# Pool-side pacing instruction ahead of each gathered row fetch

A Trainium2 kernel in raw Bass, reviewed for correctness before it was run.

## The reference

~~~python
import numpy as np
import jax
import jax.numpy as jnp
def _softmax(x, axis=-1):
    return jax.nn.softmax(x, axis=axis)
def _gelu(x):
    return jax.nn.gelu(x, approximate=True)
def _silu(x):
    return jax.nn.silu(x)
def _sigmoid(x):
    return jax.nn.sigmoid(x)
def _layernorm(x, axis=-1, eps=1e-05):
    m = jnp.mean(x, axis=axis, keepdims=True)
    v = jnp.var(x, axis=axis, keepdims=True)
    return (x - m) / jnp.sqrt(v + eps)
def _scatter_add(tgt, idx, src, axis=0):
    return tgt.at[idx].add(src)
def _segment_sum(src, seg, n):
    return jax.ops.segment_sum(src, seg, n)
kernel_name = 'mk_vit_tower_d1_tok_img1024_r4_a1c985'
def setup_inputs(seed: int=0):
    np.random.seed(seed)
    _w = jnp.asarray
    def _rec_inputs():
        import jax
        import jax.numpy as jnp
        _rk = jax.random.key(seed)
        x = -0.00016672 + 0.999947 * jax.random.normal(jax.random.fold_in(_rk, 1), (64, 3, 224, 224), jnp.float32)
        return x
    x = _rec_inputs()
    def _L0_tok_setup():
        import jax, jax.numpy as jnp
        import numpy as np
        PATCH = 16
        D_MODEL = 256
        def patchify(imgs, p):
            n, c, H, W = imgs.shape
            h, w = (H // p, W // p)
            x = imgs.reshape(n, c, h, p, w, p)
            x = jnp.einsum('nchpwq->nhwpqc', x)
            return x.reshape(n, h * w, p * p * c)
        key = jax.random.key(seed)
        k1, k2, k3 = jax.random.split(key, 3)
        val = jax.random.normal(k1, (64, 3, 96, 96), dtype=jnp.float32)
        in_dim = PATCH * PATCH * 3
        bound = 1.0 / np.sqrt(in_dim)
        W = jax.random.uniform(k2, (D_MODEL, in_dim), dtype=jnp.float32, minval=-bound, maxval=bound)
        b = jax.random.uniform(k3, (D_MODEL,), dtype=jnp.float32, minval=-bound, maxval=bound)
        return {'val': val, 'W': W, 'b': b}
    _L0_tok_all = _L0_tok_setup()
    _L0_tok_in = {k: v for k, v in _L0_tok_all.items() if k in ('W', 'b')}
    del _L0_tok_all
    def _L0_attn_setup():
        import jax, jax.numpy as jnp
        import numpy as np
        import math
        S = 128
        EPS = 1e-05
        def _rope_seq(x):
            B, L, two, s = x.shape
            half = s // 2
            pos = jnp.arange(L, dtype=jnp.float32)[:, None]
            inv_freq = 10000.0 ** (jnp.arange(half, dtype=jnp.float32) / half)
            sinusoid = pos[..., None] * inv_freq[None, None, :]
            sin = jnp.sin(sinusoid)
            cos = jnp.cos(sinusoid)
            x1, x2 = jnp.split(x, 2, axis=-1)
            return jnp.concatenate([x1 * cos - x2 * sin, x2 * cos + x1 * sin], axis=-1)
        key = jax.random.key(seed)
        ks = jax.random.split(key, 8)
        B, L, D = (8, 256, 256)
        E = 2 * D
        x = jax.random.normal(ks[0], (B, L, D), dtype=jnp.float32)
        g = jnp.ones((1,), dtype=jnp.float32)
        uv_w = jax.random.normal(ks[1], (2 * E + S, D), dtype=jnp.float32) * 0.02
        gamma = jax.random.uniform(ks[2], (2, S), dtype=jnp.float32)
        beta = jax.random.uniform(ks[3], (2, S), dtype=jnp.float32)
        w_rel = jax.random.uniform(ks[4], (2 * L - 1,), dtype=jnp.float32)
        o_w = jax.random.normal(ks[5], (D, E), dtype=jnp.float32) * 0.02
        res_scale = jnp.ones((D,), dtype=jnp.float32)
        return {'x': x, 'g': g, 'uv_w': uv_w, 'gamma': gamma, 'beta': beta, 'w_rel': w_rel, 'o_w': o_w, 'res_scale': res_scale}
    _L0_attn_all = _L0_attn_setup()
    _L0_attn_in = {k: v for k, v in _L0_attn_all.items() if k in ('g', 'uv_w', 'gamma', 'beta', 'w_rel', 'o_w', 'res_scale')}
    del _L0_attn_all
    def _L0_ffn_setup():
        import jax, jax.numpy as jnp
        import numpy as np
        DIM = 256
        DEPTH = 7
        PAR = 8
        N_NODES = 2 ** (DEPTH + 1) - 1
        WIDTH = PAR * N_NODES
        key = jax.random.key(seed)
        k1, k2, k3, k4 = jax.random.split(key, 4)
        init_k = float(np.sqrt(1.0 / DIM))
        init_k2 = float(np.sqrt(1.0 / ((DEPTH + 1) * PAR)))
        oldx = jax.random.normal(k1, (4, 512, DIM), dtype=jnp.float32)
        W_in = jax.random.uniform(k2, (WIDTH, DIM), jnp.float32, -init_k, init_k)
        b_in = jax.random.uniform(k3, (WIDTH,), jnp.float32, -init_k, init_k)
        W_out = jax.random.uniform(k4, (DIM, WIDTH), jnp.float32, -init_k2, init_k2)
        return {'oldx': oldx, 'W_in': W_in, 'b_in': b_in, 'W_out': W_out}
    _L0_ffn_all = _L0_ffn_setup()
    _L0_ffn_in = {k: v for k, v in _L0_ffn_all.items() if k in ('W_in', 'b_in', 'W_out')}
    del _L0_ffn_all
    return {'x': x, 'L0_tok_W': _L0_tok_in['W'], 'L0_tok_b': _L0_tok_in['b'], 'L0_attn_g': _L0_attn_in['g'], 'L0_attn_uv_w': _L0_attn_in['uv_w'], 'L0_attn_gamma': _L0_attn_in['gamma'], 'L0_attn_beta': _L0_attn_in['beta'], 'L0_attn_w_rel': _L0_attn_in['w_rel'], 'L0_attn_o_w': _L0_attn_in['o_w'], 'L0_attn_res_scale': _L0_attn_in['res_scale'], 'L0_ffn_W_in': _L0_ffn_in['W_in'], 'L0_ffn_b_in': _L0_ffn_in['b_in'], 'L0_ffn_W_out': _L0_ffn_in['W_out']}
def reference(x, L0_tok_W, L0_tok_b, L0_attn_g, L0_attn_uv_w, L0_attn_gamma, L0_attn_beta, L0_attn_w_rel, L0_attn_o_w, L0_attn_res_scale, L0_ffn_W_in, L0_ffn_b_in, L0_ffn_W_out):
    import jax
    import jax.numpy as jnp
    def _L0_tok_ref(val, W, b):
        import jax, jax.numpy as jnp
        import numpy as np
        PATCH = 16
        D_MODEL = 256
        def patchify(imgs, p):
            n, c, H, W = imgs.shape
            h, w = (H // p, W // p)
            x = imgs.reshape(n, c, h, p, w, p)
            x = jnp.einsum('nchpwq->nhwpqc', x)
            return x.reshape(n, h * w, p * p * c)
        patches = patchify(val, PATCH)
        return jnp.einsum('nld,md->nlm', patches, W) + b
    def _L0_attn_ref(x, g, uv_w, gamma, beta, w_rel, o_w, res_scale):
        import jax, jax.numpy as jnp
        import numpy as np
        import math
        S = 128
        EPS = 1e-05
        def _rope_seq(x):
            B, L, two, s = x.shape
            half = s // 2
            pos = jnp.arange(L, dtype=jnp.float32)[:, None]
            inv_freq = 10000.0 ** (jnp.arange(half, dtype=jnp.float32) / half)
            sinusoid = pos[..., None] * inv_freq[None, None, :]
            sin = jnp.sin(sinusoid)
            cos = jnp.cos(sinusoid)
            x1, x2 = jnp.split(x, 2, axis=-1)
            return jnp.concatenate([x1 * cos - x2 * sin, x2 * cos + x1 * sin], axis=-1)
        B, L, D = x.shape
        E = (uv_w.shape[0] - S) // 2
        sqrt_s = math.sqrt(S)
        norm = jnp.linalg.norm(x, axis=-1, keepdims=True) * D ** (-0.5)
        xn = x / jnp.maximum(norm, EPS) * g
        uv = jax.nn.silu(xn @ uv_w.T)
        u = uv[..., :E]
        v = uv[..., E:2 * E]
        base = uv[..., 2 * E:]
        base = base[:, :, None, :] * gamma[None, None] + beta
        base = _rope_seq(base)
        q = base[:, :, 0]
        k = base[:, :, 1]
        qk = jnp.einsum('bis,bjs->bij', q, k)
        idx = jnp.arange(L)[None, :] - jnp.arange(L)[:, None] + (L - 1)
        qk = qk + w_rel[idx][None]
        kernel = jnp.square(jax.nn.relu(qk / sqrt_s))
        out = u * jnp.einsum('bij,bje->bie', kernel, v)
        out = out @ o_w.T
        return x * res_scale + out
    def _L0_ffn_ref(oldx, W_in, b_in, W_out):
        import jax, jax.numpy as jnp
        import numpy as np
        DIM = 256
        DEPTH = 7
        PAR = 8
        N_NODES = 2 ** (DEPTH + 1) - 1
        WIDTH = PAR * N_NODES
        x = oldx.reshape(-1, DIM)
        B = x.shape[0]
        logits = x @ W_in.T + b_in
        decisions = (logits > 0).astype(jnp.int32).reshape(B, PAR, N_NODES)
        acts = jax.nn.silu(logits).reshape(B, PAR, N_NODES)
        current = jnp.zeros((B, PAR), dtype=jnp.int32)
        dmap = jax.nn.one_hot(current, N_NODES, dtype=acts.dtype)
        for d in range(DEPTH):
            cur_platform = 2 ** d - 1
            next_platform = 2 ** (d + 1) - 1
            moves = jnp.take_along_axis(decisions, current[..., None], axis=2)[..., 0]
            current = (current - cur_platform) * 2 + moves + next_platform
            dmap = dmap + jax.nn.one_hot(current, N_NODES, dtype=acts.dtype)
        masked = acts * jax.lax.stop_gradient(dmap)
        out = masked.reshape(B, WIDTH) @ W_out.T
        return out.reshape(oldx.shape)
    h = _L0_tok_ref(x, L0_tok_W, L0_tok_b)
    h = h + _L0_attn_ref(_layernorm(h, axis=-1), L0_attn_g, L0_attn_uv_w, L0_attn_gamma, L0_attn_beta, L0_attn_w_rel, L0_attn_o_w, L0_attn_res_scale)
    h = h + _L0_ffn_ref(_layernorm(h, axis=-1), L0_ffn_W_in, L0_ffn_b_in, L0_ffn_W_out)
    return h
_drawn_inputs = setup_inputs
def setup_inputs(seed=0):
    import zlib
    import numpy as np
    out = dict(_drawn_inputs(seed))
    spreads = {'L0_attn_res_scale': (1.0, 0.6)}
    factors = {'L0_attn_gamma': 7.087,
     'L0_attn_beta': 2.798,
     'L0_attn_w_rel': 26.382,
     'L0_ffn_W_in': 3.163,
     'L0_ffn_b_in': 8.0,
     'L0_ffn_W_out': 3.163}
    for name, (base, spread) in spreads.items():
        noise = np.random.default_rng([zlib.crc32(name.encode()), seed]).standard_normal(out[name].shape)
        drawn = base * np.exp(spread * noise) if base else spread * noise
        out[name] = jnp.asarray(drawn.astype(out[name].dtype))
    for name, factor in factors.items():
        out[name] = (out[name] * factor).astype(out[name].dtype)
    return out
~~~

## The kernel before

This version passed the check below.

Parts that the change does not touch are left out, as marked.

~~~python
from contextlib import ExitStack
import numpy as np
import concourse.bass as bass
from concourse import mybir
ALU = mybir.AluOpType
ACT = mybir.ActivationFunctionType
AXIS = mybir.AxisListType
F32 = mybir.dt.float32
F32R = mybir.dt.float32r
BF16 = mybir.dt.bfloat16
U32 = mybir.dt.uint32
P = 128
IMAGES, CHANNELS, SIDE, PATCH = 64, 3, 224, 16
GRID = SIDE // PATCH
L = GRID * GRID
PAIR = 2
T = PAIR * L
UNITS = IMAGES // PAIR
HALF = L // 2
GROUPS = T // HALF
PATCH_DIM = PATCH * PATCH * CHANNELS
XC = PATCH_DIM // P
D = 256
DC = D // P
S = 128
E = 512
EC = E // P
TREES, DEPTH = 8, 7
NODES = 2 ** (DEPTH + 1) - 1
INNER = 2 ** DEPTH - 1
ABOVE = 16
VISITED = (0.5 - ABOVE, -0.5)
LN_EPS = 1e-5
NORM_EPS = 1e-5
XRING = 3
UV = 2 * E + S
LATE, LATE_RING = 512, 2
O_PIECES = 2
GATHERED = 4
DENSE = TREES - GATHERED
PIECES = O_PIECES + GATHERED + 2 * DENSE
ROW_IN, ROW = D + 1, 2 * D + 1
ROW_SLOTS = 8
def halves(t):
    return 1 if t < GATHERED else 2
def halves_before(t):
    return sum(halves(n) for n in range(t))
HALVES = halves_before(TREES)
def gathered_before(t):
    return min(t, GATHERED)
LEAF_RUNS = tuple((2 ** d - 1, 2 ** (DEPTH - 1 - d) - 1, 2 ** (DEPTH - d), 2 ** d)
                  for d in range(DEPTH)) + ((INNER, INNER, 1, 1),)
LATE_PARTS = (1,) * O_PIECES + (2,) * GATHERED + (1 + len(LEAF_RUNS), 1) * DENSE
LATE_LOADS = (1,) * O_PIECES + (2,) * GATHERED + (1, 1 + len(LEAF_RUNS)) * DENSE
CONST_DMAS = 2
LATE_EARLY = 6
LATE_SPLITS = (((0, 1), (2,), (3,), (4,), (5,)), ((6,), (7,), (8, 9), (10, 11), (12, 13)))
RAW_ROW_DMAS = 2 * GATHERED
TABLE_DMAS = 3 + len(LEAF_RUNS)
MOMENT_STEPS = (11, 7)
BANK = 512
BANK_V = (1, 0, 1, 0)
BANK_U = (1, 0, 1, 0)
BANK_QK = (1, 0)
BANK_MIX = (1, 0) * (EC // 2)
BANK_O = (1, 0)
COL_TOK_B = 0
COL_GAMMA = COL_TOK_B + DC
COL_BETA = COL_GAMMA + 2
COL_GAMMA_SW = COL_BETA + 2
COL_BETA_SW = COL_GAMMA_SW + 2
COL_RES = COL_BETA_SW + 2
COL_G = COL_RES + DC
COL_B_IN = COL_G + GROUPS
COLS = COL_B_IN + 2 * TREES
def vit_tower(nc, x, cols, tok_w, uv_w, o_w, in_w, out_w, rel, rope, anc, ident_in, out):
    ctx = ExitStack()
    with ctx:
        def sb(name, shape, dt):
            return ctx.enter_context(nc.sbuf_tensor(name, shape, dt))
        def sem(name):
            return ctx.enter_context(nc.semaphore(name))
        col = sb("col", [P, COLS], F32)
        leaf_col = sb("leaf_col", [P, 2 * TREES], F32)
        ident = sb("ident", [P, P], F32)
        rel_bias = sb("rel_bias", [HALF, 2, L], F32)
        rope_t = sb("rope_t", [P, 2, L], F32)
        toward = sb("toward", [P, P], BF16)
        minus_half = sb("minus_half", [HALF, 2 * GROUPS], F32)
        tok_hi = sb("tok_hi", [P, XC, D], F32R)
        tok_lo = sb("tok_lo", [P, XC, D], F32R)
        uv_hi = sb("uv_hi", [P, DC, 2 * E + S], F32R)
        uv_lo = sb("uv_lo", [P, DC, 2 * E + S], F32R)
        o_hi = sb("o_hi", [P, EC, D], F32R)
        o_lo = sb("o_lo", [P, EC, D], F32R)
        in_hi = sb("in_hi", [P, HALVES, DC, P], F32R)
        in_lo = sb("in_lo", [P, HALVES, DC, P], F32R)
        outw_hi = sb("outw_hi", [P, HALVES, D], F32R)
        outw_lo = sb("outw_lo", [P, HALVES, D], F32R)
        steps = sb("steps", [P, 1], F32)
        leaf_steps = sb("leaf_steps", [P, 1], BF16)
        late_raw = sb("late_raw", [P, LATE], F32)
        x_raw = sb("x_raw", [P, XRING, T], F32)
        x_hi = sb("x_hi", [P, XRING, T], F32R)
        x_lo = sb("x_lo", [P, XRING, T], F32R)
        hT = sb("hT", [P, DC, T], F32)
        h_kept = sb("h_kept", [P, DC, T], F32)
        out_stage = sb("out_stage", [P, DC, T], F32)
        tok_major = sb("tok_major", [P, 2 * GROUPS * D], F32)
        stats = sb("stats", [HALF, GROUPS, 6], F32)
        moments = sb("moments", [HALF, 6, GROUPS], F32)
        variance = sb("variance", [HALF, 3, GROUPS], F32)
        to_root = sb("to_root", [HALF, 2 * GROUPS], F32)
        inv_root = sb("inv_root", [HALF, 2 * GROUPS], F32)
        xn_scale = sb("xn_scale", [HALF, GROUPS], F32)
        shift = sb("shift", [HALF, GROUPS], F32)
        xn = sb("xn", [P, 2, DC, T], F32R)
        ffn_x = sb("ffn_x", [P, 2, DC, T], F32R)
        bases = sb("bases", [P, 2, T], F32)
        leaf_x = sb("leaf_x", [P, GROUPS * ROW_IN], F32)
        leaf_rows = sb("leaf_rows", [P, ROW_SLOTS, ROW], F32)
        leaf_at = sb("leaf_at", [HALF, GATHERED, GROUPS], U32)
        held = sb("held", [HALF, 1], F32)
        leaf_logit = sb("leaf_logit", [HALF, GATHERED, GROUPS], F32)
        leaf_act = sb("leaf_act", [HALF, GATHERED, GROUPS], F32)
        qk = sb("qk", [P, 2, 2, T], F32R)
        u = sb("u", [P, EC * T], F32)
        v_full = sb("v_full", [HALF, 2, E], F32)
        v_hi = sb("v_hi", [HALF, GROUPS, E], F32R)
        v_lo = sb("v_lo", [HALF, GROUPS, E], F32R)
        kern_parts = sb("kern_parts", [HALF, PAIR, 2, 2, L], F32R)
        decide = sb("decide", [P, 2, T], BF16)
        taken = sb("taken", [P, T], BF16)
        hid = sb("hid", [P, 2 * 2 * T], F32)
        hid_hi = sb("hid_hi", [P, 2, 2, T], F32R)
        hid_lo = sb("hid_lo", [P, 2, 2, T], F32R)
        mix_hi = xn[:, :, :, :].rearrange("p a c t -> p (a c) t")
        mix_lo = qk[:, :, :, :].rearrange("p a c t -> p (a c) t")
        base, base_sw = bases[:, 0], bases[:, 1]
        kern = bases[0:HALF, :, :].rearrange("p m (j l) -> p m j l", j=2)
        normed2 = leaf_x[0:HALF, :].rearrange("p (g d) -> p g d", g=GROUPS)
        leaf_in_raw = [(leaf_x if t < 4 else hid)[:, t % 4 * D:(t % 4 + 1) * D].rearrange("p (m n) -> p m n", m=DC)
                       for t in range(GATHERED)]
        table = nc.dram_tensor("leaf_table", (GATHERED * P, ROW), F32, kind="Internal").ap()
        u_t = u[:, :].rearrange("p (e t) -> p e t", e=EC)
        hid_t = hid[:, :].rearrange("p (s b t) -> p s b t", s=2, b=2)
        normed = tok_major[0:HALF, 0:GROUPS * D].rearrange("p (g d) -> p g d", g=GROUPS)
        xn_tm = tok_major[0:HALF, GROUPS * D:].rearrange("p (g d) -> p g d", g=GROUPS)
        rot = [tok_major[:, n * T:(n + 1) * T] for n in range(4)]
        tok_raw = tok_major[:, 0:XC * D].rearrange("p (k d) -> p k d", k=XC)
        uv_raw = [(0, slice(0, UV), u[:, 0:UV]), (1, slice(0, UV // 2), h_kept[:, :, 0:UV // 4]),
                  (1, slice(UV // 2, UV), out_stage[:, :, 0:UV // 4])]
        toward_raw = u[:, UV:UV + 2 * P].rearrange("p (b n) -> p b n", b=2)
        late = [(o_w[:, n * 2:n * 2 + 2], o_hi[:, n * 2:n * 2 + 2], o_lo[:, n * 2:n * 2 + 2])
                for n in range(O_PIECES)]
        for t in range(GATHERED):
            late.append((None, None, None))
        for t in range(GATHERED, TREES):
            at = halves_before(t)
            late += [(in_w[:, t], in_hi[:, at:at + 2], in_lo[:, at:at + 2]),
                     (out_w[:, t], outw_hi[:, at:at + 2], outw_lo[:, at:at + 2])]
        out_acc = ctx.enter_context(nc.psum_tensor("out_acc", [P, DC, BANK], F32))
        hid_ps = ctx.enter_context(nc.psum_tensor("hid_ps", [P, 2, 2, BANK], F32))
        front = ctx.enter_context(nc.psum_tensor("front", [P, 2, BANK], F32))
        def turned(bank):
            return front[0:HALF, bank].rearrange("p (g d) -> p g d", g=2)
        const_in, tables_in = sem("const_in"), sem("tables_in")
        tok_w_in = [sem(f"tok_w{n}_in") for n in range(XC // 2)]
        uv_w_in = [sem(f"uv_w{n}_in") for n in range(3)]
        late_in = [sem(f"late{n}_in") for n in range(LATE_RING)]
        front_w_hi, front_w_lo = sem("front_w_hi"), sem("front_w_lo")
        late_hi, late_lo = sem("late_hi"), sem("late_lo")
        raw_rows_in, rows_turned, rows_built = sem("raw_rows_in"), sem("rows_turned"), sem("rows_built")
        table_ok, ones_ok, steps_ok = sem("table_ok"), sem("ones_ok"), sem("steps_ok")
        taken_ok, leaf_found, leaf_at_ok = sem("taken_ok"), sem("leaf_found"), sem("leaf_at_ok")
        rows_in = [sem(f"rows{n}_in") for n in range(ROW_SLOTS)]
        dotted, leaf_active, rows_scaled = sem("dotted"), sem("leaf_active"), sem("rows_scaled")
        rows_added, held_ok = sem("rows_added"), sem("held_ok")
        toward_ok, minus_half_ok = sem("toward_ok"), sem("minus_half_ok")
        x_in = [sem(f"x{n}_in") for n in range(XRING)]
        x_hi_ok, x_lo_ok, x_used = sem("x_hi_ok"), sem("x_lo_ok"), sem("x_used")
        h_ok, h_turned = sem("h_ok"), sem("h_turned")
        stats_ok, moments_ok, roots_ok = sem("stats_ok"), sem("moments_ok"), sem("roots_ok")
        xn_scale_ok, shift_ok = sem("xn_scale_ok"), sem("shift_ok")
        normed_ok, xn_tm_ok = sem("normed_ok"), sem("xn_tm_ok")
        xn_turned, xn_hi_ok, xn_lo_ok = sem("xn_turned"), sem("xn_hi_ok"), sem("xn_lo_ok")
        normed_turned, res_added = sem("normed_turned"), sem("res_added")
        base_ready, base_ok, base_swapped = sem("base_ready"), sem("base_ok"), sem("base_swapped")
        scaled, q_step, k_step = sem("scaled"), sem("q_step"), sem("k_step")
        qk_hi_ok, qk_lo_ok = sem("qk_hi_ok"), sem("qk_lo_ok")
        v_ready, v_ok, v_hi_ok, v_lo_ok = sem("v_ready"), sem("v_ok"), sem("v_hi_ok"), sem("v_lo_ok")
        u_ready, u_ok = sem("u_ready"), sem("u_ok")
        scores_ready, biased, squared = sem("scores_ready"), sem("biased"), sem("squared")
        kern_hi_ok, kern_lo_ok = sem("kern_hi_ok"), sem("kern_lo_ok")
        mixed, gated = sem("mixed"), sem("gated")
        mix_hi_ok, mix_lo_ok = sem("mix_hi_ok"), sem("mix_lo_ok")
        projected, h_updated = sem("projected"), sem("h_updated")
        ffn_x_turned, ffn_x_hi_ok, ffn_x_lo_ok = sem("ffn_x_turned"), sem("ffn_x_hi_ok"), sem("ffn_x_lo_ok")
        h_kept_ok = sem("h_kept_ok")
        logits_ready, decided, activated = sem("logits_ready"), sem("decided"), sem("activated")
        visits_ready, masked = sem("visits_ready"), sem("masked")
        hid_hi_ok, hid_lo_ok, tree_added = sem("hid_hi_ok"), sem("hid_lo_ok"), sem("tree_added")
        out_ready, out_stored = sem("out_ready"), sem("out_stored")
        def c(n, parts=P):
            return col[0:parts, n:n + 1]
        def first(n):
            return isinstance(n, int) and n == 0
        def late_piece(n):
            raw = late_raw[:, :] if n % 2 else None
            if raw is None:
                return out_stage[:, :, 0:LATE // 2]
            return raw.rearrange("p (a b) -> p a b", a=2)
        def late_tree(n):
            n -= O_PIECES
            return n if n < GATHERED else GATHERED + (n - GATHERED) // 2
        def late_of(t, which):
            if t < GATHERED:
                return O_PIECES + t
            return O_PIECES + GATHERED + 2 * (t - GATHERED) + which
        def late_done(n):
            return sum(LATE_PARTS[:n + 1])
        def late_landed(n):
            return 16 * sum(LATE_LOADS[n % LATE_RING:n + 1:LATE_RING])
        def late_parts(n, part):
            dst, src = late[n][part], late_piece(n)
            if dst is None:
                t = late_tree(n)
                w_in, w_out = ((in_hi, outw_hi), (in_lo, outw_lo))[part - 1]
                return [(w_in[:, t], src[:, 0].rearrange("p (m n) -> p m n", m=DC)), (w_out[:, t], src[:, 1])]
            if LATE_PARTS[n] == 1:
                return [(dst, src)]
            both = src.rearrange("p m (b n) -> p b m n", b=2)
            return [(dst[:, 0], both[:, 0])] + [
                (dst[:, 1, :, row:row + rows], both[:, 1, :, leaf:leaf + step * (rows - 1) + 1:step])
                for row, leaf, step, rows in LEAF_RUNS]
        def row_bank(t):
            return hid_ps[:, t // 2 % 2, t % 2, t // 4 * D:(t // 4 + 1) * D]
        def before(count, i, t):
            return (TREES * i + t if count is None else count(TREES) * i + count(t) if t >= 0
                    else count(TREES) * i + count(t + TREES) - count(TREES))
        def row_slot(s, g):
            return leaf_rows[0:HALF, (GROUPS * s + g) % ROW_SLOTS]
        def row_landed(i, s, g):
            n = GROUPS * s + g
            return rows_in[n % ROW_SLOTS], 16 * (GROUPS * GATHERED // ROW_SLOTS * i + n // ROW_SLOTS + 1)
        def uv_part(parts, m, at):
            dst = parts[:, m, at]
            return dst if m == 0 else dst.rearrange("p (a b) -> p a b", a=2)
        def moments_at(n, which):
            return sum(MOMENT_STEPS) * n + MOMENT_STEPS[0] * which
        def rotate(eng, n, which, step):
            a, b = rot[2 * which], rot[2 * which + 1]
            a2, b2 = (y.rearrange("p (m l) -> p m l", m=PAIR) for y in (a, b))
            cos = rope_t[:, 0].unsqueeze(1).to_broadcast([P, PAIR, L])
            sin = rope_t[:, 1].unsqueeze(1).to_broadcast([P, PAIR, L])
            eng.wait_ge(scaled, 4 * n + 4 - 2 * which)
            eng.tensor_tensor(a2, a2, cos, ALU.mult).then_inc(step, 1)
            eng.tensor_tensor(b2, b2, sin, ALU.mult).then_inc(step, 1)
            eng.wait_ge(step, 3 * n + 2)
            eng.tensor_tensor(a, a, b, ALU.add).then_inc(step, 1)
        block = ctx.enter_context(nc.Block())
        @block.sync
        def _(sp):
            def load_x(n, ks):
                for k in ks:
                    if k >= XRING or not first(n):
                        sp.wait_ge(x_hi_ok, n * XC + k - XRING + 1)
                        sp.wait_ge(x_lo_ok, n * XC + k - XRING + 1)
                    src = x[bass.ds(n, 1), k].rearrange("a p t -> (a p) t")
                    sp.dma_start(x_raw[:, k % XRING], src).then_inc(x_in[k % XRING], 16)
            def store(i):
                sp.wait_ge(out_ready, i + 1)
                dst = out[bass.ds(i, 1)].rearrange("a p c t -> (a p) c t")
                sp.dma_start(dst, out_stage[:, :, :]).then_inc(out_stored, 16)
            def load_late(ns):
                for n in ns:
                    if n >= LATE_RING:
                        sp.wait_ge(late_lo, late_done(n - LATE_RING))
                    elif n == 0:
                        sp.wait_ge(front_w_lo, XC // 2 + len(uv_raw))
                    landed = late_in[n % LATE_RING]
                    src, dst = late[n][0], late_piece(n)
                    if src is None:
                        t = late_tree(n)
                        sp.dma_start(dst[:, 0].rearrange("p (m n) -> p m n", m=DC),
                                     in_w[:, t, :, 0:P]).then_inc(landed, 16)
                        sp.dma_start(dst[:, 1], out_w[:, t, 0]).then_inc(landed, 16)
                        continue
                    if LATE_LOADS[n] == 1:
                        sp.dma_start(dst, src).then_inc(landed, 16)
                        continue
                    sp.dma_start(dst[:, 0], src[:, 0]).then_inc(landed, 16)
                    for row, leaf, step, rows in LEAF_RUNS:
                        sp.dma_start(dst[row:row + rows, 1],
                                     src[leaf:leaf + step * (rows - 1) + 1:step, 1]).then_inc(landed, 16)
            for k in range(0, XC, 2):
                load_x(0, range(k, min(k + 2, XRING)))
                sp.dma_start(tok_raw[:, k:k + 2], tok_w[:, k:k + 2]).then_inc(tok_w_in[k // 2], 16)
            load_x(0, range(XRING, XC))
            for dst, src in ((col[:, :], cols), (ident[:, :], ident_in)):
                sp.dma_start(dst, src).then_inc(const_in, 16)
            for n, (m, at, dst) in enumerate(uv_raw):
                src = uv_w[:, m, at] if m == 0 else uv_w[:, m, at].rearrange("p (a b) -> p a b", a=2)
                sp.dma_start(dst, src).then_inc(uv_w_in[n], 16)
            for dst, src in ((rope_t[:, :, :], rope), (toward_raw, anc), (rel_bias[:, :, :], rel)):
                sp.dma_start(dst, src).then_inc(tables_in, 16)
            for t in range(GATHERED):
                sp.dma_start(leaf_in_raw[t], in_w[:, t, :, P:2 * P]).then_inc(raw_rows_in, 16)
                sp.dma_start(leaf_rows[:, t, ROW_IN:ROW], out_w[:, t, 1]).then_inc(raw_rows_in, 16)
            load_late(range(O_PIECES))
            for row, leaf, step, rows in LEAF_RUNS:
                src = cols[leaf:leaf + step * (rows - 1) + 1:step, COL_B_IN:COL_B_IN + 2 * TREES]
                sp.dma_start(leaf_col[row:row + rows], src).then_inc(tables_in, 16)
            load_x(1, range(XRING))
            load_late(range(O_PIECES, O_PIECES + 2))
            sp.wait_ge(rows_built, GATHERED + 1)
            for t in range(GATHERED):
                sp.dma_start(table[t * P:(t + 1) * P, :], leaf_rows[:, t]).then_inc(table_ok, 16)
            load_late(range(O_PIECES + 2, LATE_EARLY))
            load_x(1, range(XRING, XC))
            load_x(2, range(XRING))
            load_late(range(LATE_EARLY, PIECES))
            load_x(2, range(XRING, XC))
            load_x(3, range(XRING))
            store(0)
            with sp.Fori(1, UNITS - 3) as i:
                load_x(i + 2, range(XRING, XC))
                load_x(i + 3, range(XRING))
                store(i)
            load_x(UNITS - 1, range(XRING, XC))
            store(UNITS - 3)
            store(UNITS - 2)
            store(UNITS - 1)
            sp.wait_ge(out_stored, 16 * (UNITS + 1))
        @block.gpsimd
        def _(pool):
            def split_late(ns):
                for n in ns:
                    pool.wait_ge(late_in[n % LATE_RING], late_landed(n))
                    for hi, raw in late_parts(n, 1):
                        pool.tensor_copy(hi, raw).then_inc(late_hi, 1)
                    pool.wait_ge(late_hi, late_done(n))
                    for (lo, raw), (hi, _) in zip(late_parts(n, 2), late_parts(n, 1)):
                        pool.tensor_tensor(lo, raw, hi.bitcast(F32), ALU.subtract).then_inc(late_lo, 1)
            def norm_roots(n, which):
                if n is None:
                    return
                pool.wait_ge(moments_ok, moments_at(n, which) + MOMENT_STEPS[which])
                size = (2 - which) * GROUPS
                pool.tensor_tensor(inv_root[:, 0:size], to_root[:, 0:size], minus_half[:, 0:size],
                                   ALU.pow).then_inc(roots_ok, 1)
                pool.wait_ge(roots_ok, 2 * n + which + 1)
                pool.tensor_tensor(shift[:, :], moments[:, 4], inv_root[:, 0:GROUPS], ALU.mult).then_inc(shift_ok, 1)
                if which == 0:
                    pool.tensor_tensor(xn_scale[:, :], inv_root[:, GROUPS:], col[0:HALF, COL_G:COL_G + GROUPS],
                                       ALU.mult).then_inc(xn_scale_ok, 1)
            def fetch_rows(i, s, g):
                if i is None:
                    return
                if g == 0:
                    if first(i) and s == 0:
                        pool.wait_ge(table_ok, GATHERED * 16)
                    pool.wait_ge(leaf_at_ok, GATHERED * i + s + 1)
                    if GROUPS * (s + 1) > ROW_SLOTS or not first(i):
                        pool.wait_ge(rows_added, GATHERED * i + s + 1 - ROW_SLOTS // GROUPS)
                    if s > 0 or not first(i):
                        pool.wait_ge(held_ok, GATHERED * i + s)
                    pool.tensor_tensor(held[:, :], minus_half[:, 0:1], minus_half[:, 0:1], ALU.mult).then_inc(held_ok, 1)
                pool.indirect_dma_start(
                    row_slot(s, g), None, table,
                    bass.IndirectOffsetOnAxis(ap=leaf_at[:, s, g:g + 1], axis=0),
                    element_offset=s * P * ROW).then_inc(row_landed(i, s, g)[0], 16)
            def late_splits(i, n, k):
                if n is not None and first(n):
                    split_late(LATE_SPLITS[0][k])
                elif i is not None and first(i):
                    split_late(LATE_SPLITS[1][k])
            def body(p, i, n, nx):
                late_splits(i, n, 0)
                late_splits(i, n, 1)
                fetch_rows(i, 0, 0)
                fetch_rows(i, 0, 1)
                fetch_rows(i, 0, 2)
                fetch_rows(i, 0, 3)
                fetch_rows(i, 1, 0)
                late_splits(i, n, 2)
                fetch_rows(i, 1, 1)
                fetch_rows(i, 1, 2)
                fetch_rows(i, 1, 3)
                late_splits(i, n, 3)
                fetch_rows(i, 2, 0)
                fetch_rows(i, 2, 1)
                fetch_rows(i, 2, 2)
                fetch_rows(i, 2, 3)
                fetch_rows(i, 3, 0)
                late_splits(i, n, 4)
                fetch_rows(i, 3, 1)
                fetch_rows(i, 3, 2)
                fetch_rows(i, 3, 3)
                norm_roots(n, 1)
                norm_roots(nx, 0)
            pool.memset(minus_half[:, :], -0.5).then_inc(minus_half_ok, 1)
            pool.wait_ge(minus_half_ok, 1)
            pool.wait_ge(const_in, CONST_DMAS * 16)
            body(None, None, None, 0)
            body(None, None, 0, 1)
            body(None, 0, 1, 2)
            body(0, 1, 2, 3)
            with pool.Fori(2, UNITS - 2) as i:
                body(i - 1, i, i + 1, i + 2)
            body(UNITS - 3, UNITS - 2, UNITS - 1, None)
            body(UNITS - 2, UNITS - 1, None, None)
            body(UNITS - 1, None, None, None)
        @block.scalar
        def _(act):
            def high(out, src, done):
                act.activation(out, src, ACT.Copy).then_inc(done, 1)
            def x_high(n, k):
                if n is None:
                    return
                act.wait_ge(x_in[k % XRING], 32 * n + 16 * (k // XRING + 1))
                if k >= XRING or not first(n):
                    act.wait_ge(x_used, n * XC + k - XRING + 1)
                high(x_hi[:, k % XRING], x_raw[:, k % XRING], x_hi_ok)
                if first(n) and k % 2 == 0:
                    act.wait_ge(tok_w_in[k // 2], 16)
                    high(tok_hi[:, k:k + 2], tok_raw[:, k:k + 2], front_w_hi)
            def copy_h(n, m):
                if n is None:
                    return
                if m == 0:
                    act.wait_ge(x_used, n * XC + XC)
                    if first(n):
                        act.wait_ge(const_in, CONST_DMAS * 16)
                    if not first(n):
                        act.wait_ge(h_updated, 2 * n)
                act.activation(hT[:, m], hid_ps[:, 0, m, 0:T], ACT.Identity,
                               bias=c(COL_TOK_B + m)).then_inc(h_ok, 1)
            def norm_apply(n, which, g):
                if n is None:
                    return
                if g == 0:
                    act.wait_ge(shift_ok, 2 * n + which + 1)
                    if first(n) and which == 0:
                        act.wait_ge(front_w_lo, XC // 2)
                    if first(n) and which == 1:
                        act.wait_ge(rows_turned, GATHERED)
                    if which == 1 and not first(n):
                        act.wait_ge(dotted, GROUPS * GATHERED * n)
                dst = normed[:, g] if which == 0 else normed2[:, g, 0:D]
                act.activation(dst, turned(g // 2)[:, g % 2], ACT.Identity, bias=shift[:, g:g + 1],
                               scale=inv_root[:, g:g + 1]).then_inc(normed_ok, 1)
            def make_xn(n, g):
                if n is None:
                    return
                if g == 0:
                    act.wait_ge(xn_scale_ok, n + 1)
                act.wait_ge(normed_ok, 2 * GROUPS * n + g + 1)
                act.activation(xn_tm[:, g], normed[:, g], ACT.Copy,
                               scale=xn_scale[:, g:g + 1]).then_inc(xn_tm_ok, 1)
            def xn_high(n, m):
                if n is None:
                    return
                act.wait_ge(xn_turned, 2 * n + m + 1)
                high(xn[:, 0, m], front[:, m, 0:T], xn_hi_ok)
            def silu_base(n):
                if n is None:
                    return
                act.wait_ge(base_ready, n + 1)
                half = S // 2
                act.activation(base_sw[0:half], front[half:S, 0, 0:T], ACT.Silu).then_inc(base_swapped, 1)
                act.activation(base_sw[half:S], front[0:half, 0, 0:T], ACT.Silu).then_inc(base_swapped, 1)
                act.activation(base[:, :], front[:, 0, 0:T], ACT.Silu).then_inc(base_ok, 1)
            def scale_base(n, which):
                if n is None:
                    return
                if which == 1:
                    act.wait_ge(normed_turned, 2 * n + 2)
                    act.wait_ge(base_ok, n + 1)
                    act.wait_ge(base_swapped, 2 * n + 2)
                act.activation(rot[2 * which], base[:, :], ACT.Identity, bias=c(COL_BETA + which),
                               scale=c(COL_GAMMA + which)).then_inc(scaled, 1)
                act.activation(rot[2 * which + 1], base_sw[:, :], ACT.Identity, bias=c(COL_BETA_SW + which),
                               scale=c(COL_GAMMA_SW + which)).then_inc(scaled, 1)
            def silu_v(n, g):
                if n is None:
                    return
                act.wait_ge(v_ready, GROUPS * n + g + 1)
                if g >= 2:
                    act.wait_ge(v_lo_ok, GROUPS * n + g - 1)
                act.activation(v_full[:, g % 2], front[0:HALF, BANK_V[g]], ACT.Silu).then_inc(v_ok, 1)
            def v_high(n, g):
                if n is None:
                    return
                act.wait_ge(v_ok, GROUPS * n + g + 1)
                high(v_hi[:, g], v_full[:, g % 2], v_hi_ok)
            def silu_u(n, e):
                if n is None:
                    return
                act.wait_ge(u_ready, EC * n + e + 1)
                if first(n) and e == 2:
                    act.wait_ge(steps_ok, 3)
                act.activation(u_t[:, e], front[:, BANK_U[e], 0:T], ACT.Silu).then_inc(u_ok, 1)
            def qk_high(n, which):
                if n is None:
                    return
                act.wait_ge((q_step, k_step)[which], 3 * n + 3)
                high(qk[:, 0, which], rot[2 * which], qk_hi_ok)
            def kern_high(n, m):
                if n is None:
                    return
                act.wait_ge(squared, PAIR * n + m + 1)
                high(kern_parts[:, m, :, 0], kern[:, m], kern_hi_ok)
            def mix_high(n, e):
                if n is None:
                    return
                act.wait_ge(gated, EC * n + e + 1)
                high(mix_hi[:, e], u_t[:, e], mix_hi_ok)
            def ffn_x_high(n, m):
                if n is None:
                    return
                act.wait_ge(ffn_x_turned, 2 * n + m + 1)
                if m == 0 and not first(n):
                    act.wait_ge(logits_ready, HALVES * n)
                high(ffn_x[:, 0, m], front[:, m, 0:T], ffn_x_hi_ok)
            def keep_h(i):
                if i is None:
                    return
                act.wait_ge(h_updated, 2 * i + 2)
                act.wait_ge(out_stored, 16 * (i + 1))
                if first(i):
                    act.wait_ge(late_lo, late_done(PIECES - 1))
                act.activation(out_stage[:, :, :], h_kept[:, :, :], ACT.Copy).then_inc(h_kept_ok, 1)
            def silu_tree(i, t, b):
                if i is None:
                    return
                if b >= halves(t):
                    return
                if b == 1:
                    act.wait_ge(logits_ready, HALVES * i + halves_before(t + 1))
                else:
                    act.wait_ge(decided, TREES * i + t + 1)
                if b == halves(t) - 1 and (t >= 2 or not first(i)):
                    act.wait_ge(hid_lo_ok, TREES * i + t - 1)
                elif first(i) and t == 0:
                    act.wait_ge(rows_turned, GATHERED)
                if first(i) and t == GATHERED and b == 1:
                    act.wait_ge(tables_in, TABLE_DMAS * 16)
                bias = leaf_col[:, 2 * t + 1:2 * t + 2] if b == 1 else c(COL_B_IN + 2 * t)
                act.activation(hid_t[:, t % 2, b], hid_ps[:, t % 2, b, 0:T], ACT.Silu,
                               bias=bias).then_inc(activated, 1)
            def hid_high(i, t):
                if i is None:
                    return
                act.wait_ge(masked, HALVES * i + halves_before(t + 1))
                if t >= 2 or not first(i):
                    act.wait_ge(tree_added, 2 * (TREES * i + t - 1))
                high(hid_hi[:, t % 2, 0:halves(t)], hid_t[:, t % 2, 0:halves(t)], hid_hi_ok)
            def leaf_number(i, s):
                if i is None:
                    return
                act.wait_ge(leaf_found, GATHERED * i + s + 1)
                if not first(i):
                    act.wait_ge(dotted, GROUPS * (GATHERED * (i - 1) + s + 1))
                act.activation(leaf_at[:, s], hid_ps[0:HALF, s % 2, 1, T:T + GROUPS],
                               ACT.Copy).then_inc(leaf_at_ok, 1)
            def leaf_silu(i, s):
                if i is None:
                    return
                act.wait_ge(dotted, GROUPS * (GATHERED * i + s + 1))
                act.activation(leaf_act[:, s], leaf_logit[:, s], ACT.Silu).then_inc(leaf_active, 1)
            def scale_rows(i, s):
                if i is None:
                    return
                act.wait_ge(leaf_active, GATHERED * i + s + 1)
                for g in range(GROUPS):
                    w = row_slot(s, g)[:, ROW_IN:ROW]
                    act.activation(w, w, ACT.Copy, scale=leaf_act[:, s, g:g + 1]).then_inc(rows_scaled, 1)
            def build_rows():
                act.wait_ge(const_in, CONST_DMAS * 16)
                act.activation(leaf_rows[:, 0:GATHERED, D:ROW_IN],
# ... lines 582 to 1281 left out
def kernel(**inputs):
# ... lines 1283 to 1312 left out
    aps = {name: nc.dram_tensor(name, v.shape, F32, kind="ExternalInput").ap() for name, v in arrays.items()}
    out = nc.dram_tensor("out", (UNITS, P, DC, T), F32, kind="ExternalOutput").ap()
# ... lines 1315 to 1319 left out
~~~

## The change

The change spaces out the indirect DMAs that fetch leaf rows from the DRAM table. Before each fetch, GpSimd runs a short `pow` over `PAUSE` elements of a new scratch tensor `pace`. The source row is set to 1.0 once at the start, and the result goes to a second row that nothing consumes. The arithmetic of the tower is unchanged; only the timing of the row fetches moves.

~~~diff
--- before.py
+++ after.py
@@ -58,8 +58,9 @@
 RAW_ROW_DMAS = 2 * GATHERED
 TABLE_DMAS = 3 + len(LEAF_RUNS)
 MOMENT_STEPS = (11, 7)
 BANK = 512
+PAUSE = 5
 BANK_V = (1, 0, 1, 0)
 BANK_U = (1, 0, 1, 0)
 BANK_QK = (1, 0)
 BANK_MIX = (1, 0) * (EC // 2)
@@ -120,8 +121,9 @@
         leaf_x = sb("leaf_x", [P, GROUPS * ROW_IN], F32)
         leaf_rows = sb("leaf_rows", [P, ROW_SLOTS, ROW], F32)
         leaf_at = sb("leaf_at", [HALF, GATHERED, GROUPS], U32)
         held = sb("held", [HALF, 1], F32)
+        pace = sb("pace", [HALF, 2, PAUSE], F32)
         leaf_logit = sb("leaf_logit", [HALF, GATHERED, GROUPS], F32)
         leaf_act = sb("leaf_act", [HALF, GATHERED, GROUPS], F32)
         qk = sb("qk", [P, 2, 2, T], F32R)
         u = sb("u", [P, EC * T], F32)
@@ -172,8 +174,9 @@
         late_hi, late_lo = sem("late_hi"), sem("late_lo")
         raw_rows_in, rows_turned, rows_built = sem("raw_rows_in"), sem("rows_turned"), sem("rows_built")
         table_ok, ones_ok, steps_ok = sem("table_ok"), sem("ones_ok"), sem("steps_ok")
         taken_ok, leaf_found, leaf_at_ok = sem("taken_ok"), sem("leaf_found"), sem("leaf_at_ok")
+        paced, pace_ok = sem("paced"), sem("pace_ok")
         rows_in = [sem(f"rows{n}_in") for n in range(ROW_SLOTS)]
         dotted, leaf_active, rows_scaled = sem("dotted"), sem("leaf_active"), sem("rows_scaled")
         rows_added, held_ok = sem("rows_added"), sem("held_ok")
         toward_ok, minus_half_ok = sem("toward_ok"), sem("minus_half_ok")
@@ -359,14 +362,16 @@
                     return
                 if g == 0:
                     if first(i) and s == 0:
                         pool.wait_ge(table_ok, GATHERED * 16)
+                        pool.wait_ge(pace_ok, 1)
                     pool.wait_ge(leaf_at_ok, GATHERED * i + s + 1)
                     if GROUPS * (s + 1) > ROW_SLOTS or not first(i):
                         pool.wait_ge(rows_added, GATHERED * i + s + 1 - ROW_SLOTS // GROUPS)
                     if s > 0 or not first(i):
                         pool.wait_ge(held_ok, GATHERED * i + s)
                     pool.tensor_tensor(held[:, :], minus_half[:, 0:1], minus_half[:, 0:1], ALU.mult).then_inc(held_ok, 1)
+                pool.tensor_tensor(pace[:, 1], pace[:, 0], pace[:, 0], ALU.pow).then_inc(paced, 1)
                 pool.indirect_dma_start(
                     row_slot(s, g), None, table,
                     bass.IndirectOffsetOnAxis(ap=leaf_at[:, s, g:g + 1], axis=0),
                     element_offset=s * P * ROW).then_inc(row_landed(i, s, g)[0], 16)
@@ -398,8 +403,9 @@
                 fetch_rows(i, 3, 2)
                 fetch_rows(i, 3, 3)
                 norm_roots(n, 1)
                 norm_roots(nx, 0)
+            pool.memset(pace[:, :, :], 1.0).then_inc(pace_ok, 1)
             pool.memset(minus_half[:, :], -0.5).then_inc(minus_half_ok, 1)
             pool.wait_ge(minus_half_ok, 1)
             pool.wait_ge(const_in, CONST_DMAS * 16)
             body(None, None, None, 0)
~~~

## The check

The check is the build for the chip, then a run in the instruction-level simulator with its race detector on. The run must end, and the outputs must be finite and agree with the reference within bounds. The ways it can end:

A. it passes
B. a data race: two accesses to the same memory (SBUF, PSUM or DRAM) that nothing orders, a PSUM bank conflict among them
C. a semaphore race: a wait that different increments can meet, or an increment or clear that is not ordered with a wait and can change what the wait sees
D. deadlock or hang: instructions wait on each other for ever, whether the build finds the cycle, the simulator stops, or the run times out
E. NaN or inf turns up in an output or on the way
F. wrong values: finite, but they differ from the reference by more than the check allows
G. a read of memory that was never written or still holds another tile's data, or an access out of bounds
H. the build refuses the kernel: no space, an operand or instruction that the hardware rules do not allow, or a check of the builder such as low-precision accumulation
I. the chip stops the program with an error

## The review, before the run

**What is touched.** One SBUF tensor is new, `pace` of shape [98, 2, 5] fp32. Two semaphores are new, `pace_ok` and `paced`. A memset is added at the start of the Pool program, and one `tensor_tensor` is added per `fetch_rows` call. Nothing that feeds the output reads `pace`.

**Reads of `pace[:, 0]`.** The memset writes both rows and increments `pace_ok`. The first fetch (`first(i) and s == 0`, `g == 0`) does `pool.wait_ge(pace_ok, 1)`. That fetch runs in `body(None, 0, 1, 2)`, where `i` is the integer 0, so the wait is really emitted. All later reads come after it on the same queue, and row 0 is never written again. This is safe, with no uninitialised read.

**First write of `pace[:, 1]`.** It overwrites what the memset put there, and the same `pace_ok` wait orders it. This is safe.

**Later writes of `pace[:, 1]`.** This is the place that deserves the least trust. The line `pool.tensor_tensor(pace[:, 1], pace[:, 0], pace[:, 0], ALU.pow).then_inc(paced, 1)` runs 4 × 4 = 16 times per unit, 512 times over 32 units. Every run writes the same 20 bytes on the same 98 partitions.

`paced` is incremented each time, but no `wait_ge(paced, …)` appears in the change. For unit 0 and `s == 0`, Pool issues held, pow (g=0), DMA, pow (g=1), DMA, pow (g=2) and so on. For `g > 0` the function emits no wait at all. The second pow is therefore issued with nothing showing that the first one completed.

The DMA between them does not help. It touches `row_slot`, `table` and `leaf_at`, and its issue does not signal that an earlier Pool instruction has completed.

Across `s`, the wait `pool.wait_ge(held_ok, GATHERED * i + s)` covers Pool's work only up to the previous `held` write. That write is issued before the four pows of its `s`, so it proves nothing about them. The `rows_added` wait goes through DMA completions, not through the pows.

The neighbouring `held` has the same form: constant inputs and a scratch output that nobody reads. It is guarded by `if s > 0 or not first(i): pool.wait_ge(held_ok, …)`. That wait has no other use than ordering one write of `held` after the last one. The file therefore treats a same-engine write after write on Pool as needing a completion wait, and the new line lacks its counterpart. The matching guard would be a wait on `paced` for `GROUPS * (GATHERED * i + s) + g` before the pow.

The Trainium skill's GPSIMD reference says that completion of a Pool instruction gates only what waits on its semaphore and does not hold back the next Pool instruction. Silicon may still keep one core's own writes in order, and the value is always 1.0. A wrong result is therefore not the risk; a report from the race detector is. The case for a pass is that the detector might exempt same-engine writes that follow each other.

**Counts and hang.** `paced` reaches 512, level with `dotted` at 4 × 4 × 32 = 512 and below the x-load semaphores, which reach about 1024. Nothing waits on it, so it cannot block. `pace_ok` is met before the Pool program enters any body. No cycle is added.

**Semaphore races.** `pace_ok` has one incrementer and one wait value, and `paced` has no wait. This is safe.

**Build.** `ALU.pow` in a Pool `tensor_tensor` on fp32 is already used in `norm_roots`. Shapes agree at [98, 5], and both inputs start at partition 0. `pace` adds 40 bytes per partition to roughly 223,000 already allocated, so the space is tight but the addition is small. About a hundred semaphores are in use, under the 256 on the core, of which some are reserved.

**Numerics.** 1.0 to the power 1.0 is finite and unused. The outputs do not change.

**Row buffers.** The guards on `leaf_rows`, `leaf_at` and `rows_in` are unchanged, and a delay on Pool weakens none of them.

Chances: A 0.30, B 0.62, C 0.02, D 0.01, E 0.01, F 0.01, G 0.01, H 0.02, I 0.00

Forecast: B

## The result

The version failed with a data race.

~~~text
RaceCondition: Single-core race (core 0)
WRITE(pace) without proper synchronization with prior op WRITE(pace) which is Pool instruction #57, but this WRITE is only synchronized with Pool instructions through #54.
Prior Instruction I-379 :  PL TensorTensor out=[dt.float32@pace_set+5:[[10, 98], [1, 5]]] in=[dt.float32@pace_set:[[10, 98], [1, 5]], dt.float32@pace_set:[[10, 98], [1, 5]]] op=AluOpType.pow  update:S[paced]++1
Current Instruction I-383 :  PL TensorTensor out=[dt.float32@pace_set+5:[[10, 98], [1, 5]]] in=[dt.float32@pace_set:[[10, 98], [1, 5]], dt.float32@pace_set:[[10, 98], [1, 5]]] op=AluOpType.pow  update:S[paced]++1
~~~

## The repair

A later version passed the same check. Against the failing version:

~~~diff
--- before.py
+++ after.py
@@ -364,18 +364,20 @@
                     if first(i) and s == 0:
                         pool.wait_ge(table_ok, GATHERED * 16)
                         pool.wait_ge(pace_ok, 1)
                     pool.wait_ge(leaf_at_ok, GATHERED * i + s + 1)
                     if GROUPS * (s + 1) > ROW_SLOTS or not first(i):
                         pool.wait_ge(rows_added, GATHERED * i + s + 1 - ROW_SLOTS // GROUPS)
                     if s > 0 or not first(i):
                         pool.wait_ge(held_ok, GATHERED * i + s)
                     pool.tensor_tensor(held[:, :], minus_half[:, 0:1], minus_half[:, 0:1], ALU.mult).then_inc(held_ok, 1)
+                if g > 0 or s > 0 or not first(i):
+                    pool.wait_ge(paced, GROUPS * (GATHERED * i + s) + g)
                 pool.tensor_tensor(pace[:, 1], pace[:, 0], pace[:, 0], ALU.pow).then_inc(paced, 1)
                 pool.indirect_dma_start(
                     row_slot(s, g), None, table,
                     bass.IndirectOffsetOnAxis(ap=leaf_at[:, s, g:g + 1], axis=0),
                     element_offset=s * P * ROW).then_inc(row_landed(i, s, g)[0], 16)
             def late_splits(i, n, k):
                 if n is not None and first(n):
                     split_late(LATE_SPLITS[0][k])
                 elif i is not None and first(i):
~~~

## Why

The fault is the added line `pool.tensor_tensor(pace[:, 1], pace[:, 0], pace[:, 0], ALU.pow).then_inc(paced, 1)`. Every call of `fetch_rows` with a unit writes the same row, `pace[:, 1]`. The failing version increments `paced` after each write and never waits on it.

The order in unit 0 is as follows. `body(None, 0, 1, 2)` runs `late_splits` for pieces 6 and 7, because `first(i)` holds and n is 1. `fetch_rows(0, 0, 0)` then waits on `table_ok`, `pace_ok` and `leaf_at_ok`, and issues `held`, the first pow and the indirect DMA. The wait on `pace_ok` orders the first pow after the memset.

`fetch_rows(0, 0, 1)` has g = 1, so it skips the whole `if g == 0:` block. It issues the second pow with no wait at all between it and the first. That is the first pair of pows in program order, and nothing orders the two.

The message reports such a pair. Both instructions write `pace_set+5`, which is row 1 of a tensor with `PAUSE = 5`, and both read row 0. The earlier one is Pool instruction #57, and the later one is synchronized only through #54.

The distance of three fits this first pair. Counting back from the first pow gives `held`, then the `late_lo` subtract of piece 7, then its `late_hi` copy. `LATE_PARTS[7]` is 1, so piece 7 has one of each. `pool.wait_ge(late_hi, late_done(n))` for piece 7 proves that copy complete. If the copy is #54, the subtract is #55, `held` is #56 and the pow is #57. This is an inference, since the message names no trip and the numbering rule is not printed.

The waits already inside `fetch_rows` do not order the pows within one `s`. `pool.wait_ge(held_ok, GATHERED * i + s)` stands only at g = 0. It proves the `held` write of the previous `s`, which was issued before that `s`'s four pows.

The repair adds `if g > 0 or s > 0 or not first(i):` and `pool.wait_ge(paced, GROUPS * (GATHERED * i + s) + g)`. With `GROUPS` and `GATHERED` both 4, the threshold is 16i + 4s + g. That is exactly the number of pows issued before this one: 1 for (0, 0, 1), 4 for (0, 1, 0) and 16 for (1, 0, 0). Each pow therefore starts only after all earlier ones have completed.

The condition skips only the very first pow, which has no predecessor among the pows and is covered by `pace_ok`. The two added lines are the whole repair, and the repaired version passed. They put a real order between the writes, so they remove the race and do not hide it.

The evidence does not settle which later pairs would also have been reported. The word "through" suggests that a wait on one Pool instruction covers all earlier ones. In that case some pairs were already ordered by chance. One example is (0, 1, 0) and (0, 1, 1), which have the split of pieces 8 and 9 and its `late_hi` waits between them. Another is the step to the next unit, where `pool.wait_ge(roots_ok, ...)` in `norm_roots` follows the fetches. A wait only at the uncovered pairs might therefore pass; not run. It is also not settled whether a completed fetch DMA vouches for the pow issued before it.

## On a chip

No harm to the outputs is shown: by the code, the memset and every pow put 1.0 in `pace[:, 1]`, and nothing reads it. The Trainium skill's GPSIMD Engine Reference says that a Pool instruction's completion holds back only what waits on its semaphore, and that each core serves its own partitions of every instruction, so these overlapping writes come from the same core with the same value. Whether one core's successive writes can land out of order is not stated; here it would make no difference to the result.

## The review in hindsight

The review was right in both letter and cause. The deciding step was to follow `fetch_rows` with g > 0: "For `g > 0` the function emits no wait at all. The second pow is therefore issued with nothing showing that the first one completed."

It then read the neighbouring `held` guard as the file's own rule for rewriting a scratch operand on Pool, and gave the wait value that the repair uses.

One step was left incomplete. The review followed `held_ok` and `rows_added` but not two of Pool's other waits on its own work, `late_hi` in `split_late` and `roots_ok` in `norm_roots`. These lines bear on how far Pool is already known to have completed, and so on which later pairs are exposed. The first pair has no wait of any kind between its two pows, so the forecast did not depend on this.

## What to carry to other kernels

When a change adds an instruction that writes a fixed scratch buffer on every trip, count the write after write against itself, even on one engine (TensorE's matmuls and transposes apart) and even when nobody reads the result. The race detector in this run did not take program order on Pool as ordering, and an issued DMA between the two writes did not help. For each new semaphore that is incremented, check whether anything waits on it; for a scratch write like this one, with an increment of 1 per write, the threshold to look for is the number of earlier writes. A guard on a neighbouring scratch buffer that seems to serve no reader is a sign that the new buffer may need one too.
